# A change to a kernel

A Trainium2 kernel in raw Bass for eight cores. Each change is traced through the code before it is run; then its result is given, and at the end why.

## The inputs

From the reference program:

~~~python
kernel_name = 'mk_seq_postln_d1_jaxref_1024_58aef8'
def setup_inputs(seed: int = 0):
    np.random.seed(seed)
    _w = jnp.asarray
    def _L0_attn_setup():
        import jax, jax.numpy as jnp
        import numpy as np
        B, S, D, H = (2, 2048, 1024, 16)
        HD = D // H
        def _rope_cos_sin(seq_len, head_dim, base=10000.0):
            i = jnp.arange(head_dim // 2, dtype=jnp.float32)
            theta = base ** (-2.0 * i / head_dim)
            m = jnp.arange(seq_len, dtype=jnp.float32)
            ang = jnp.outer(m, theta)
            return (jnp.cos(ang), jnp.sin(ang))
        def _apply_rope(x, cos, sin):
            xr = x[..., 0::2]
            xi = x[..., 1::2]
            c = cos[None, :, None, :]
            s = sin[None, :, None, :]
            out_r = xr * c - xi * s
            out_i = xr * s + xi * c
            return jnp.stack([out_r, out_i], axis=-1).reshape(x.shape)
        key = jax.random.key(seed)
        ks = jax.random.split(key, 7)
        sc = 1.0 / np.sqrt(D)
        return {'x': jax.random.normal(ks[0], (B, S, D), dtype=jnp.float32), 'wq_w': jax.random.normal(ks[1], (D, D), dtype=jnp.float32) * sc, 'wq_b': jax.random.normal(ks[2], (D,), dtype=jnp.float32) * 0.01, 'wk_w': jax.random.normal(ks[3], (D, D), dtype=jnp.float32) * sc, 'wk_b': jax.random.normal(ks[4], (D,), dtype=jnp.float32) * 0.01, 'wv_w': jax.random.normal(ks[5], (D, D), dtype=jnp.float32) * sc, 'wv_b': jax.random.normal(ks[6], (D,), dtype=jnp.float32) * 0.01}
    _L0_attn_in = _L0_attn_setup()
    def _L0_ffn_setup():
        import jax, jax.numpy as jnp
        import numpy as np
        FP8_MAX = 448.0
        SCALE = 1.0
        _FP8_DTYPE = getattr(jnp, 'float8_e4m3fn', jnp.float16)
        def quantize_e4m3(t, scale):
            return jnp.clip(t / scale, -FP8_MAX, FP8_MAX).astype(_FP8_DTYPE)
        key = jax.random.key(seed)
        kx, kw = jax.random.split(key)
        B, N, C, F = (8, 4096, 1024, 1024)
        x = jax.random.normal(kx, (B, N, C), dtype=jnp.float32)
        weight = jax.random.normal(kw, (F, C), dtype=jnp.float32) * 0.02
        bias = jnp.zeros((F,), dtype=jnp.float32)
        return {'x': x, 'weight': weight, 'bias': bias}
    _L0_ffn_in = _L0_ffn_setup()
    _d = {
        "L0_attn_x": _L0_attn_in["x"],
        "L0_attn_wq_w": _L0_attn_in["wq_w"],
        "L0_attn_wq_b": _L0_attn_in["wq_b"],
        "L0_attn_wk_w": _L0_attn_in["wk_w"],
        "L0_attn_wk_b": _L0_attn_in["wk_b"],
        "L0_attn_wv_w": _L0_attn_in["wv_w"],
        "L0_attn_wv_b": _L0_attn_in["wv_b"],
        "L0_ffn_weight": _L0_ffn_in["weight"],
        "L0_ffn_bias": _L0_ffn_in["bias"],
    }
    _x0 = _d["L0_attn_x"]
    _d["L0_attn_x"] = jax.random.normal(jax.random.fold_in(jax.random.key(seed), 1), (8, 2048, 1024), dtype=_x0.dtype)
    del _x0
    return _d
~~~

## The kernel

This version passes the check below.

~~~python
import numpy as np
import ml_dtypes
import concourse.bass as bass
import concourse.mybir as mybir
from concourse.bass_utils import run_bass_kernel_spmd
from contextlib import ExitStack
F32 = mybir.dt.float32
BF16 = mybir.dt.bfloat16
F8 = mybir.dt.float8e4
AF = mybir.ActivationFunctionType
ALU = mybir.AluOpType
B, S, D, H, HD = 8, 2048, 1024, 16, 64
NT = S // 128
NC = D // 128
NP = H // 2
SHIFT = -8.0
EPS = 1e-5
SWAP = [k ^ 1 for k in range(32)]
NB = 32
NSTEP = NB * NT
SPLIT = 28
def block_of(b):
    if b < 16:
        return b // 8, (b % 8) // 2, b % 2
    if b < SPLIT:
        return 2 + b % 4 // 2, (b - 16) // 4, b % 2
    return 2 + b % 2, 3, (b - SPLIT) // 2
def q_block(p, c):
    return 8 * (p // 2) + 2 * c + p % 2 if p < 4 else 16 + 4 * c + p - 4
JOBS = []
JIDX = {}
FILL = {}
JEND = {}
MMS = {"K": 8, "Q": 8, "V": 16, "T": 4, "F": 8}
def place(job, n0, n1):
    j = len(JOBS)
    JOBS.append(job)
    JIDX[job] = j
    total = MMS[job[0]]
    lo = 0
    for n in range(n0, n1):
        hi = total * (n - n0 + 1) // (n1 - n0)
        if hi > lo:
            FILL.setdefault(n, []).append((j, lo, hi))
            lo = hi
    JEND[j] = n1 - 1
def place_run(jobs, n0, n1):
    ticks = 8 * len(jobs)
    t = 0
    for n in range(n0, n1):
        end = ticks * (n - n0 + 1) // (n1 - n0)
        while t < end:
            job, lo = jobs[t // 8], t % 8
            hi = min(8, lo + end - t)
            w = MMS[job[0]] // 8
            if lo == 0:
                JIDX[job] = len(JOBS)
                JOBS.append(job)
            j = JIDX[job]
            FILL.setdefault(n, []).append((j, lo * w, hi * w))
            t += hi - lo
            if hi == 8:
                JEND[j] = n
place(("K", 0, 0), -1, 0)
place(("Q", 0, 0), -1, 0)
for _n, _jobs in ((0, [("V", 0, 0), ("V", 0, 1)]), (1, [("K", 1, 0)]),
                  (2, [("Q", 1, 0), ("K", 0, 1)]), (3, [("V", 0, 2), ("V", 0, 3)]), (4, [("K", 1, 1)]),
                  (5, [("Q", 0, 1)]), (6, [("K", 0, 2)]), (7, [("V", 0, 4), ("V", 0, 5)]), (8, [("K", 1, 2)]),
                  (9, [("Q", 1, 1)]), (10, [("K", 0, 3)]), (11, [("V", 0, 6), ("V", 0, 7)]), (12, [("K", 1, 3)])):
    for _job in _jobs:
        place(_job, _n, _n + 1)
FIRST = len(JOBS)
_run = [("Q", _p, _c) for _c in (2, 3) for _p in (0, 1)]
for _g in (1, 2):
    _run += [("K", 2 * _g, _c) for _c in range(4)] + [("Q", 2 * _g, 0)] + [("V", _g, _i) for _i in range(8)]
    _run += [("K", 2 * _g + 1, _c) for _c in range(4)] + [("Q", 2 * _g + 1, 0)]
    if _g == 1:
        _run += [("Q", _p, _c) for _c in range(1, 4) for _p in (2, 3)]
place_run(_run, 13, 256)
_run = [("K", 6, _c) for _c in range(4)] + [("Q", 6, 0)] + [("V", 3, _i) for _i in range(8)]
_run += [("K", 7, _c) for _c in range(4)] + [("Q", 7, 0)]
place_run(_run, 256, 300)
place_run([("Q", _p, 1) for _p in range(4, 8)], 300, 322)
GROUPS = []
BN1, YQ, Y1, BN2, OUT, RS1, RS2 = {}, {}, {}, {}, {}, {}, {}
def at(table, n, what):
    table.setdefault(n, []).append(what)
def layernorm1(tiles, bn, rs, yq, y):
    GROUPS.append(tuple(tiles))
    at(RS1, rs, len(GROUPS) - 1)
    for k, t in enumerate(tiles):
        at(BN1, bn[k], t)
        at(YQ, yq[k], t)
        at(Y1, y[k], t)
def transpose(t, n):
    place(("T", t, 0), n, n + 1)
    place(("T", t, 1), n, n + 1)
def second(t, bn, rs, out):
    at(BN2, bn, t)
    at(RS2, rs, t)
    at(OUT, out, t)
layernorm1((0, 1), (322, 324), 327, (328, 329), (332, 336))
layernorm1((2, 3), (334, 339), 343, (345, 350), (347, 352))
layernorm1((4, 5), (386, 390), 393, (394, 400), (397, 404))
layernorm1((6, 7), (405, 409), 412, (414, 420), (416, 422))
layernorm1((8, 9), (450, 453), 456, (457, 461), (459, 463))
layernorm1((10, 11), (465, 469), 472, (473, 478), (475, 480))
layernorm1((12, 13), (483, 486), 489, (491, 496), (493, 498))
def tile(t, n, a, b):
    for half in range(2):
        place(("T", t + 1, half), n, n + a)
        place(("F", t, half), n + a, n + a + b)
        n += a + b
place(("Q", 4, 2), 323, 327)
place(("Q", 5, 2), 327, 331)
place(("T", 0, 0), 332, 334)
place(("T", 0, 1), 334, 336)
tile(0, 336, 2, 4)
tile(1, 348, 2, 4)
place(("Q", 6, 2), 360, 364)
tile(2, 364, 2, 4)
place(("Q", 7, 2), 376, 380)
place(("F", 3, 0), 380, 384)
place(("F", 3, 1), 385, 389)
place(("Q", 4, 3), 389, 394)
place(("Q", 5, 3), 394, 399)
place(("T", 4, 0), 399, 401)
place(("T", 4, 1), 401, 403)
tile(4, 403, 3, 4)
tile(5, 417, 3, 4)
place(("Q", 6, 3), 431, 435)
tile(6, 435, 3, 4)
place(("Q", 7, 3), 449, 454)
place(("F", 7, 0), 454, 458)
place(("F", 7, 1), 459, 463)
place(("T", 8, 0), 463, 465)
place(("T", 8, 1), 465, 467)
tile(8, 467, 2, 3)
tile(9, 477, 2, 3)
tile(10, 487, 1, 3)
tile(11, 496, 1, 3)
tile(12, 504, 1, 3)
place(("F", 13, 0), 514, 515)
place(("F", 13, 1), 515, 516)
for _t in range(12):
    _n = JEND[JIDX["F", _t, 1]]
    second(_t, _n + 1, _n + 4, _n + 6)
second(12, 512, 513, 517)
second(13, 518, 518, 519)
TAIL = 14
layernorm1((14, 15), (514, 514), 515, (516, 516), (518, 518))
for _t in (14, 15):
    transpose(_t, 518)
for _k, _t in enumerate((14, 15)):
    for _c2 in range(2):
        place(("F", _t, _c2), 519 + _k, 520 + _k)
    second(_t, 519 + _k, 519 + _k, 520 + _k)
NEND = 527
EVAC = {}
for _j in range(len(JOBS)):
    at(EVAC, JEND[_j], _j)
GROUP_OF = {t: gi for gi, ts in enumerate(GROUPS) for t in ts}
def on_act(j):
    kind = JOBS[j][0]
    return (j < FIRST and kind in "KQ") or (kind == "T" and JOBS[j][2] == 1)
def in_scores(j):
    return JOBS[j][0] == "T" and JOBS[j][1] >= TAIL
BANK, BEFORE = {}, {}
_turn = [j for j in range(len(JOBS)) if not in_scores(j)]
for _k, _j in enumerate(_turn):
    BANK[_j] = _k % 2
    BEFORE[_j] = _turn[_k - 2] if _k >= 2 else None
DVE_EVACS = np.cumsum([0 if on_act(j) else 1 for j in range(len(JOBS))]).tolist()
ACT_EVACS = np.cumsum([1 if on_act(j) else 0 for j in range(len(JOBS))]).tolist()
UNITS = [j for j, job in enumerate(JOBS) if job[0] in "KQ"]
UNIT = {JOBS[j]: u for u, j in enumerate(UNITS)}
PV_AT = {}
for _n in range(NSTEP + 2):
    _b, _kt = _n // NT, _n % NT
    if _b == 0 or _kt < 2 or _kt > 4 or _n >= NSTEP:
        PV_AT[_n] = [_n - 2] if _n >= 2 else []
    else:
        PV_AT[_n] = {2: [], 3: [_n - 3], 4: [_n - 3, _n - 2]}[_kt]
NORM_AT = {16 * (b + 1) + 1: b for b in range(NB)}
NRM_READ, NRM_DONE = [], []
for _b in range(NB):
    _base = NRM_DONE[-1] if _b else 0
    NRM_READ.append(_base + (3 if _b >= SPLIT else 2))
    NRM_DONE.append(NRM_READ[-1] + 1)
NQ = 16
QUANT_AT = {68 + 16 * (q // 2) + 6 * (q % 2): q for q in range(NQ)}
def needs(t):
    return 19 + 4 * (t // 4) if t < 12 else 29 + 2 * ((t - 12) // 2)
def build_nc():
    nc = bass.Bass("TRN2", target_bir_lowering=False)
    def hin(name, shape, dt=F32):
        return nc.dram_tensor(name, list(shape), dt, kind="ExternalInput").ap()
    x_h = hin("x", (4, 128, 4, D))
    xt_h = hin("xTc", (4, 128, NC, 512))
    wq_h = hin("wqg", (NP, 128, NC, 128))
    wk_h = hin("wkg", (NP, 128, NC, 128))
    wv_h = hin("wvg", (4, 128, NC, 256))
    wf_h = hin("wfh", (NQ, 128, 512))
    bq_h = hin("bq", (128, 8))
    bk_h = hin("bk", (128, 8))
    bv_h = hin("bvrep", (128, D))
    bf_h = hin("bfrep", (128, D))
    tab_h = hin("tab", (128, 4, 2, 512), BF16)
    eyb_h = hin("eyebf", (128, 128), BF16)
    out_h = nc.dram_tensor("out", [S, D], F32, kind="ExternalOutput").ap()
    base = 16512
    top = [base]
    def sb(name, shape, dt=F32, offset=None):
        size = int(np.prod(shape[1:])) * {F32: 4, BF16: 2, F8: 1}[dt]
        if offset is None:
            offset = top[0]
            top[0] += (size + 31) // 32 * 32
        return nc.alloc_sbuf_tensor_at(name, list(shape), dt, offset=offset)
    eyebf = sb("eyebf_s", (128, 128), BF16)
    eye8 = sb("eye8", (128, 128), F8)
    bq_s = sb("bq_s", (128, 8))
    bk_s = sb("bk_s", (128, 8))
    rc_s = sb("rc_s", (128, 8))
    bn = sb("bn", (128, 8, 12))
    mv = sb("mv", (128, 8, 2))
    lnv = sb("lnv", (128, 8))
    rstd = sb("rstd", (128, 8))
    xr = sb("xr", (128, NT, D))
    xT_at = top[0]
    xT = sb("xT", (128, 4, NC, 512), BF16)
    kT = sb("kT", (128, 2, 2, S), BF16)
    qT = sb("qT", (128, 8, 512), BF16)
    va = sb("va", (128, 2, NT, 260), BF16)
    tab = sb("tab_s", (128, 4, 2, 512), BF16)
    PT = sb("PT", (128, 4, 1024), BF16)
    wk = sb("wk", (128, 2, NC, 128), BF16)
    wq = sb("wq", (128, 4, NC, 128), BF16)
    wv = sb("wv", (128, NC, 256), BF16)
    wfq = sb("wfq", (128, NC, D), BF16)
    bv_s = sb("bv_s", (128, D))
    wst_at = top[0]
    wst = sb("wst", (128, 2, 512))
    w16 = sb("w16", (128, 512))
    w8 = sb("w8", (128, 3, 512), F8)
    wd = sb("wd", (128, 512), BF16)
    on_s = sb("on_s", (128, 512))
    raw = sb("raw", (128, 2, 512), BF16)
    t1 = sb("t1", (128, 512), BF16)
    t2 = sb("t2", (128, 512), BF16)
    t3 = sb("t3", (128, 512), BF16)
    assert top[0] <= 229344, top[0]
    zf = sb("zf", (128, 4, D), offset=xT_at)
    yqT = sb("yqT", (128, 2, NC, 128), BF16, offset=wst_at)
    yq8 = sb("yq8", (128, 2, D), F8, offset=wst_at + 4096)
    with ExitStack() as ctx:
        ps_sc = ctx.enter_context(nc.psum_tensor("ps_sc", [128, 2, 1024], F32))
        ps_pv = ctx.enter_context(nc.psum_tensor("ps_pv", [128, 2, 512], F32))
        ps_j = ctx.enter_context(nc.psum_tensor("ps_j", [128, 2, 512], F32))
        def sem(name):
            return ctx.enter_context(nc.semaphore(name))
        y_bias = sem("y_bias")
        ld_bias, ld_eye, ld_wv, ld_bvr = map(sem, ("ld_bias", "ld_eye", "ld_wv", "ld_bvr"))
        ld_bv0 = sem("ld_bv0")
        ld_tab = [sem("ld_tab%d" % c) for c in range(4)]
        ld_wk = [sem("ld_wk%d" % c) for c in range(2)]
        ld_wq = [sem("ld_wq%d" % c) for c in range(4)]
        ld_x0 = [sem("ld_x0_%d" % k) for k in range(2)]
        ld_x = [sem("ld_x%d" % c) for c in range(4)]
        ld_xr = [sem("ld_xr%d" % c) for c in range(4)]
        ld_wf = [sem("ld_wf%d" % c) for c in range(2)]
        ones_ok, eye8_ok, warm_ok = map(sem, ("ones_ok", "eye8_ok", "warm_ok"))
        job_mm, dve_out, act_out = map(sem, ("job_mm", "dve_out", "act_out"))
        rope = sem("rope")
        sc_done, exp_done, pv_done, nrm = map(sem, ("sc_done", "exp_done", "pv_done", "nrm"))
        wq_dve = sem("wq_dve")
        bn1, rs1, y_ok, yq_ok = map(sem, ("bn1", "rs1", "y_ok", "yq_ok"))
        bn2, rs2, o_ok = map(sem, ("bn2", "rs2", "o_ok"))
        st_out = [sem("st_out%d" % c) for c in range(4)]
        block = ctx.enter_context(nc.Block())
        def bank_of(j):
            if in_scores(j):
                _, t, half = JOBS[j]
                return ps_sc.ap()[:, t - TAIL, half * 512:half * 512 + 512]
            return ps_j.ap()[:, BANK[j], :]
        def evicted(e, j):
            if on_act(j):
                e.wait_ge(act_out, ACT_EVACS[j])
            else:
                e.wait_ge(dve_out, DVE_EVACS[j])
        def bank_free(e, j):
            if in_scores(j):
                e.wait_ge(exp_done, NSTEP)
            elif BEFORE[j] is not None:
                evicted(e, BEFORE[j])
        @block.sync
        def _(e):
            e.dma_start(out=bk_s[:], in_=bk_h).then_inc(ld_bias, 16)
            e.dma_start(out=bq_s[:], in_=bq_h).then_inc(ld_bias, 16)
            e.wait_ge(ld_wk[0], 16)
            e.dma_start(out=tab[:, 0], in_=tab_h[:, 0]).then_inc(ld_tab[0], 16)
            e.wait_ge(ld_wq[0], 16)
            e.dma_start(out=bv_s[:, 0:256], in_=bv_h[:, 0:256]).then_inc(ld_bv0, 16)
            e.wait_ge(ld_wq[1], 16)
            e.dma_start(out=tab[:, 1], in_=tab_h[:, 1]).then_inc(ld_tab[1], 16)
            e.wait_ge(ld_x[1], 16)
            e.dma_start(out=tab[:, 2], in_=tab_h[:, 2]).then_inc(ld_tab[2], 16)
            e.wait_ge(ld_x[2], 16)
            e.dma_start(out=tab[:, 3], in_=tab_h[:, 3]).then_inc(ld_tab[3], 16)
            e.wait_ge(ld_x[3], 16)
            e.dma_start(out=bv_s[:, 256:1024], in_=bv_h[:, 256:1024]).then_inc(ld_bvr, 16)
            e.dma_start(out=eyebf[:], in_=eyb_h).then_inc(ld_eye, 16)
            def load_wf(q):
                if q >= 2:
                    e.wait_ge(wq_dve, 6 * (q - 2) + 4)
                e.dma_start(out=wst[:, q % 2, :], in_=wf_h[q]).then_inc(ld_wf[q % 2], 16)
            e.wait_ge(sc_done, 40)
            load_wf(0)
            load_wf(1)
            for q in range(2, NQ):
                load_wf(q)
            for i in range(NT):
                e.wait_ge(o_ok, i + 1)
                e.dma_start(out=out_h[i * 128:(i + 1) * 128, :], in_=zf[:, i % 4, :]).then_inc(st_out[i % 4], 16)
            for c in range(4):
                e.wait_ge(st_out[c], 64)
        @block.gpsimd
        def _(e):
            e.dma_start(out=wk[:, 0], in_=wk_h[0]).then_inc(ld_wk[0], 16)
            for k in range(2):
                e.dma_start(out=xT[:, 0, 4 * k:4 * k + 4], in_=xt_h[0, :, 4 * k:4 * k + 4]).then_inc(ld_x0[k], 16)
            e.dma_start(out=wq[:, 0], in_=wq_h[0]).then_inc(ld_wq[0], 16)
            e.dma_start(out=wv[:], in_=wv_h[0]).then_inc(ld_wv, 16)
            e.dma_start(out=wk[:, 1], in_=wk_h[1]).then_inc(ld_wk[1], 16)
            e.dma_start(out=wq[:, 1], in_=wq_h[1]).then_inc(ld_wq[1], 16)
            e.memset(va.ap().rearrange("p b t (h d) -> p (b t h) d", d=65)[:, :, 64:65], 1.0).then_inc(ones_ok, 1)
            for c in range(1, 4):
                e.dma_start(out=xT[:, c], in_=xt_h[c]).then_inc(ld_x[c], 16)
            for c in range(4):
                e.dma_start(out=xr[:, 4 * c:4 * c + 4, :], in_=x_h[c]).then_inc(ld_xr[c], 16)
            def load_k(p):
                e.wait_ge(job_mm, JIDX["K", p - 2, 3] + 1)
                e.dma_start(out=wk[:, p % 2], in_=wk_h[p]).then_inc(ld_wk[p % 2], 16)
            def load_q(p):
                if p >= 4:
                    e.wait_ge(job_mm, JIDX["Q", p - 4, 3] + 1)
                e.dma_start(out=wq[:, p % 4], in_=wq_h[p]).then_inc(ld_wq[p % 4], 16)
            for g in range(1, 4):
                load_k(2 * g)
                e.wait_ge(job_mm, JIDX["V", g - 1, 7] + 1)
                e.dma_start(out=wv[:], in_=wv_h[g]).then_inc(ld_wv, 16)
                load_k(2 * g + 1)
                load_q(2 * g)
                load_q(2 * g + 1)
            for i in range(NT):
                e.wait_ge(y_ok, i + 1)
                if i:
                    e.wait_ge(y_bias, 16 * i)
                e.dma_start(out=xr[:, i, :], in_=bf_h, accum_op=ALU.add).then_inc(y_bias, 16)
        @block.tensor
        def _(e):
            e.wait_ge(ones_ok, 1)
            def job_part(j, lo, hi):
                job = JOBS[j]
                kind, total = job[0], MMS[job[0]]
                ps = bank_of(j)
                if lo == 0:
                    bank_free(e, j)
                if kind in "KQ":
                    _, p, c = job
                    w = wk[:, p % 2] if kind == "K" else wq[:, p % 4]
                    if lo == 0:
                        if kind == "K":
                            e.wait_ge(ld_wk[p % 2], 16 * (p // 2 + 1))
                        else:
                            e.wait_ge(ld_wq[p % 4], 16 * (p // 4 + 1))
                        if c:
                            e.wait_ge(ld_x[c], 16)
                    for cc in range(lo, hi):
                        if j == 0 and cc % 4 == 0:
                            e.wait_ge(ld_x0[cc // 4], 16)
                        i = e.matmul(ps, w[:, cc, :], xT[:, c, cc, :],
                                     start=(cc == 0), stop=(cc == NC - 1))
                elif kind == "V":
                    _, g, v = job
                    if lo == 0:
                        e.wait_ge(ld_wv, 16 * (g + 1))
                        if v >= 2:
                            e.wait_ge(ld_x[v // 2], 16)
                    for m in range(lo, hi):
                        st, cc = 2 * v + m // 8, m % 8
                        i = e.matmul(ps[:, (m // 8) * 256:(m // 8 + 1) * 256],
                                     xT[:, st // 4, cc, (st % 4) * 128:(st % 4 + 1) * 128], wv[:, cc, :],
                                     start=(m == 0), stop=(m == 15), skip_group_check=True)
                elif kind == "T":
                    _, t, half = job
                    if lo == 0:
                        e.wait_ge(yq_ok, t + 1)
                        e.wait_ge(eye8_ok, 1)
                    for m in range(lo, hi):
                        ct = 4 * half + m
                        i = e.matmul(ps[:, m * 128:(m + 1) * 128], yq8[:, t % 2, ct * 128:(ct + 1) * 128],
                                     eye8[:], start=True, stop=True)
                else:
                    _, t, c2 = job
                    if lo == 0:
                        evicted(e, JIDX["T", t, 0])
                        evicted(e, JIDX["T", t, 1])
                        e.wait_ge(wq_dve, 6 * NQ)
                    for cc in range(lo, hi):
                        i = e.matmul(ps, yqT[:, t % 2, cc, :], wfq[:, cc, c2 * 512:(c2 + 1) * 512],
                                     start=(cc == 0), stop=(cc == NC - 1))
                if hi == total:
                    i.then_inc(job_mm, 1)
            def scores(n):
                b, kt = n // NT, n % NT
                g, qc, hp = block_of(b)
                if n >= 2:
                    e.wait_ge(exp_done, n - 1)
                if b < SPLIT:
                    if kt == 0:
                        e.wait_ge(rope, 4 * (UNIT["Q", 2 * g + hp, qc] + 1))
                    if kt % 4 == 0 and qc == 0:
                        e.wait_ge(rope, 4 * (UNIT["K", 2 * g + hp, kt // 4] + 1))
                    for half in range(2):
                        r0 = half * 64
                        i = e.matmul(ps_sc[:, n % 2, half * 512:(half + 1) * 512],
                                     kT[r0:r0 + 64, g % 2, hp, kt * 128:(kt + 1) * 128],
                                     qT[r0:r0 + 64, q_block(2 * g + hp, qc) % 8, :],
                                     start=True, stop=True, tile_position=(r0, 0))
                else:
                    q0 = 256 * hp
                    if kt == 0:
                        e.wait_ge(rope, 4 * (UNIT["Q", 2 * g, qc] + 1))
                        e.wait_ge(rope, 4 * (UNIT["Q", 2 * g + 1, qc] + 1))
                    for m in range(4):
                        pr, half = m // 2, m % 2
                        r0 = half * 64
                        i = e.matmul(ps_sc[:, n % 2, half * 512 + pr * 256:half * 512 + pr * 256 + 256],
                                     kT[r0:r0 + 64, g % 2, pr, kt * 128:(kt + 1) * 128],
                                     qT[r0:r0 + 64, q_block(2 * g + pr, qc) % 8, q0:q0 + 256],
                                     start=True, stop=True, tile_position=(r0, 0))
                i.then_inc(sc_done, 1)
            def pv(n):
                b, kt = n // NT, n % NT
                g, qc, hp = block_of(b)
                e.wait_ge(exp_done, n + 1)
                if kt == 0 and b:
                    e.wait_ge(nrm, NRM_READ[b - 1])
                if kt % 2 == 0 and b in (0, 8, 16, 18):
                    evicted(e, JIDX["V", g, kt // 2])
                for half in range(2):
                    for t in range(4):
                        h = 2 * (hp if b < SPLIT else t // 2) + half
                        i = e.matmul(ps_pv[:, half, t * 65:t * 65 + 65],
                                     PT[:, n % 4, half * 512 + t * 128:half * 512 + (t + 1) * 128],
                                     va[:, g % 2, kt, h * 65:h * 65 + 65],
                                     start=(kt == 0 and t == 0), stop=(kt == NT - 1 and t == 3),
                                     skip_group_check=True)
                i.then_inc(pv_done, 1)
            for n in range(-1, NEND):
                if 0 <= n < NSTEP:
                    scores(n)
                for j, lo, hi in FILL.get(n, ()):
                    job_part(j, lo, hi)
                for m in PV_AT.get(n, ()):
                    pv(m)
        @block.scalar
        def _(e):
            def rstd_of(mv_sem, mv_count, s0, k, rs_sem, rs_count):
                e.wait_ge(mv_sem, mv_count)
                e.activation(lnv[:, s0:s0 + k], mv[:, s0:s0 + k, 1], AF.Ln, bias=EPS, scale=1.0).then_inc(rs_sem, 1)
                e.wait_ge(rs_sem, rs_count + 1)
                e.activation(rstd[:, s0:s0 + k], lnv[:, s0:s0 + k], AF.Exp, bias=0.0, scale=-0.5).then_inc(rs_sem, 1)
            e.wait_ge(warm_ok, 1)
            e.activation(lnv[:, 0:1], lnv[:, 0:1], AF.Exp, bias=0.0, scale=1.0)
            for n in range(-1, NEND):
                if 0 <= n < NSTEP:
                    e.wait_ge(sc_done, n + 1)
                    if n >= 4:
                        e.wait_ge(pv_done, n - 3)
                    e.activation(PT[:, n % 4, :], ps_sc[:, n % 2, :], AF.Exp,
                                 bias=SHIFT, scale=0.125).then_inc(exp_done, 1)
                for j in EVAC.get(n, ()):
                    if on_act(j):
                        e.wait_ge(job_mm, j + 1)
                        if JOBS[j][0] == "T":
                            _, t, half = JOBS[j]
                            if t >= 2:
                                e.wait_ge(job_mm, JIDX["F", t - 2, 1] + 1)
                            elif t == 0:
                                e.wait_ge(wq_dve, 6 * NQ)
                            e.activation(yqT.ap()[:, t % 2, 4 * half:4 * half + 4, :],
                                         bank_of(j).rearrange("p (c t) -> p c t", t=128),
                                         AF.Copy, bias=0.0, scale=1.0).then_inc(act_out, 1)
                        else:
                            kind, p, c = JOBS[j]
                            u = UNIT[JOBS[j]]
                            if u == 0:
                                e.wait_ge(ld_bias, 32)
                            if u >= 2:
                                e.wait_ge(rope, 4 * (u - 2) + 2)
                            bias_s = bk_s if kind == "K" else bq_s
                            e.activation(raw[:, u % 2, :], bank_of(j), AF.Identity,
                                         bias=bias_s[:, p:p + 1], scale=1.0).then_inc(act_out, 1)
                for gi in RS1.get(n, ()):
                    ts = GROUPS[gi]
                    rstd_of(bn1, 3 * (ts[-1] + 1), ts[0] % 4, len(ts), rs1, 2 * gi)
                for t in RS2.get(n, ()):
                    rstd_of(bn2, 3 * (t + 1), 4 + t % 4, 1, rs2, 2 * t)
        @block.vector
        def _(e):
            e.memset(lnv[:, 0:1], 0.0).then_inc(warm_ok, 1)
            def evac(j):
                job = JOBS[j]
                kind = job[0]
                ps = bank_of(j)
                e.wait_ge(job_mm, j + 1)
                if kind in "KQ":
                    _, p, c = job
                    u = UNIT[job]
                    e.wait_ge(rope, 4 * (u - 2) + 2)
                    bias_s = bk_s if kind == "K" else bq_s
                    e.tensor_scalar_add(raw[:, u % 2, :], ps, bias_s[:, p:p + 1]).then_inc(dve_out, 1)
                elif kind == "V":
                    _, g, v = job
                    if g == 0:
                        e.wait_ge(ld_bv0, 16)
                    else:
                        e.wait_ge(ld_bvr, 16)
                    if g >= 2:
                        e.wait_ge(pv_done, 128 * (g - 1))
                    e.wait_ge(ones_ok, 1)
                    dst = va.ap()[:, g % 2, 2 * v:2 * v + 2, :].rearrange("p t (h d) -> p t h d", d=65)[:, :, :, 0:64]
                    bv = bv_s.ap()[:, g * 256:(g + 1) * 256].rearrange("p (o h d) -> p o h d", o=1, d=64)
                    e.tensor_add(dst, ps.rearrange("p (t h d) -> p t h d", t=2, d=64),
                                 bv.to_broadcast([128, 2, 4, 64])).then_inc(dve_out, 1)
                elif kind == "T":
                    _, t, half = job
                    if t >= 2:
                        e.wait_ge(job_mm, JIDX["F", t - 2, 1] + 1)
                    elif t == 0:
                        e.wait_ge(wq_dve, 6 * NQ)
                    e.tensor_copy(yqT.ap()[:, t % 2, 4 * half:4 * half + 4, :],
                                  ps.rearrange("p (c t) -> p c t", t=128)).then_inc(dve_out, 1)
                else:
                    _, t, c2 = job
                    e.wait_ge(y_bias, 16 * (t + 1))
                    if t >= 4:
                        e.wait_ge(st_out[t % 4], 16 * (t // 4))
                    e.tensor_add(zf[:, t % 4, c2 * 512:(c2 + 1) * 512], ps,
                                 xr[:, t, c2 * 512:(c2 + 1) * 512]).then_inc(dve_out, 1)
            def rope_unit(u):
                kind, p, c = JOBS[UNITS[u]]
                g = p // 2
                evicted(e, UNITS[u])
                e.wait_ge(ld_tab[c], 16)
                if u >= 1:
                    e.wait_ge(rope, 4 * u)
                e.tensor_mul(t1[:], raw[:, u % 2, :], tab[:, c, 0, :]).then_inc(rope, 1)
                e.tensor_mul(t2[:], raw[:, u % 2, :], tab[:, c, 1, :]).then_inc(rope, 1)
                e.wait_ge(rope, 4 * u + 2)
                e.stream_shuffle(t3.ap().bitcast(F32), t2.ap().bitcast(F32),
                                 mask=SWAP).then_inc(rope, 1)
                e.wait_ge(rope, 4 * u + 3)
                if kind == "K":
                    if g >= 2:
                        e.wait_ge(sc_done, 128 * (g - 1))
                    dst = kT[:, g % 2, p % 2, c * 512:(c + 1) * 512]
                else:
                    if g >= 1:
                        e.wait_ge(sc_done, 16 * (q_block(p, c) - 7))
                    dst = qT[:, q_block(p, c) % 8, :]
                e.tensor_add(dst, t1[:],
                             t3[:]).then_inc(rope, 1)
            def norm(b):
                g, qc, hp = block_of(b)
                k = NRM_DONE[b - 1] if b else 0
                rc = rc_s.ap().rearrange("p (h t one) -> p h t one", h=2, one=1)
                acc = ps_pv.ap()[:, :, 0:260].rearrange("p h (t d) -> p h t d", d=65)
                e.wait_ge(pv_done, (b + 1) * NT)
                if b:
                    e.wait_ge(nrm, k)
                e.reciprocal(rc, acc[:, :, :, 64:65]).then_inc(nrm, 1)
                e.wait_ge(nrm, k + 1)
                if b < SPLIT:
                    on = on_s.ap().rearrange("p (h t d) -> p h t d", h=2, t=4)
                    e.tensor_mul(on, acc[:, :, :, 0:64], rc.to_broadcast([128, 2, 4, 64])).then_inc(nrm, 1)
                    e.wait_ge(nrm, k + 2)
                    e.wait_ge(ld_xr[qc], 16)
                    c0 = (4 * g + 2 * hp) * 64
                    xsl = xr.ap()[:, qc * 4:qc * 4 + 4, c0:c0 + 128].rearrange("p t (h d) -> p h t d", h=2)
                    e.tensor_add(xsl, xsl, on).then_inc(nrm, 1)
                else:
                    on = on_s.ap().rearrange("p (q r h d) -> p h r q d", q=2, r=2, h=2)
                    for h in range(2):
                        e.tensor_mul(on[:, h], acc[:, h, :, 0:64].rearrange("p (r q) d -> p r q d", r=2),
                                     rc[:, h].rearrange("p (r q) one -> p r q one", r=2).to_broadcast(
                                         [128, 2, 2, 64])).then_inc(nrm, 1)
                    e.wait_ge(nrm, k + 3)
                    t0 = 12 + 2 * hp
                    xsl = xr[:, t0:t0 + 2, g * 256:(g + 1) * 256]
                    e.tensor_add(xsl, xsl, on_s.ap().rearrange("p (q c) -> p q c", q=2)).then_inc(nrm, 1)
            def quant(q):
                w = wst[:, q % 2, :]
                k = 6 * q
                e.wait_ge(ld_wf[q % 2], 16 * (q // 2 + 1))
                if q:
                    e.wait_ge(wq_dve, k)
                e.tensor_scalar(w16[:], w, 0.0625, 28.0, ALU.mult, ALU.min).then_inc(wq_dve, 1)
                e.tensor_scalar(w8[:, 0, :], w, 1.0, -1.0, ALU.min, ALU.max, saturate=False).then_inc(wq_dve, 1)
                e.wait_ge(wq_dve, k + 1)
                e.tensor_scalar(w8[:, 1, :], w16[:], -28.0, 1.0, ALU.max, ALU.mult,
                                saturate=False).then_inc(wq_dve, 1)
                e.tensor_scalar(w8[:, 2, :], w16[:], 0.0625, -0.0625, ALU.min, ALU.max,
                                saturate=False).then_inc(wq_dve, 1)
                e.wait_ge(wq_dve, k + 4)
                e.tensor_sub(wd[:], w8[:, 1, :], w8[:, 2, :]).then_inc(wq_dve, 1)
                e.wait_ge(wq_dve, k + 5)
                e.scalar_tensor_tensor(wfq[:, q // 2, (q % 2) * 512:(q % 2 + 1) * 512], wd[:], 16.0, w8[:, 0, :],
                                       ALU.mult, ALU.add).then_inc(wq_dve, 1)
            def bn_tile(src, slot, done, count):
                e.bn_stats(bn[:, slot, 0:6], src[:, 0:512]).then_inc(done, 1)
                e.bn_stats(bn[:, slot, 6:12], src[:, 512:1024]).then_inc(done, 1)
                e.wait_ge(done, count + 2)
                e.bn_aggr(mv[:, slot, :], bn[:, slot, :]).then_inc(done, 1)
            def fp8(i):
                s = i % 4
                e.wait_ge(rs1, 2 * (GROUP_OF[i] + 1))
                if i >= 2:
                    e.wait_ge(job_mm, JIDX["T", i - 2, 1] + 1)
                else:
                    e.wait_ge(wq_dve, 6 * NQ)
                e.tensor_scalar(yq8[:, i % 2, :], xr[:, i, :], mv[:, s, 0:1], rstd[:, s:s + 1],
                                ALU.subtract, ALU.mult, saturate=False).then_inc(yq_ok, 1)
            def first_norm(i):
                s = i % 4
                e.wait_ge(yq_ok, i + 1)
                e.tensor_scalar(xr[:, i, :], xr[:, i, :], mv[:, s, 0:1], rstd[:, s:s + 1],
                                ALU.subtract, ALU.mult).then_inc(y_ok, 1)
            late = []
            for n in range(-1, NEND):
                for j in EVAC.get(n, ()):
                    if not on_act(j):
                        evac(j)
                    if j in UNITS:
                        late.append(UNITS.index(j))
                if n in NORM_AT:
                    norm(NORM_AT[n])
                if n < 16 or n >= NSTEP or n % 16 not in (15, 0):
                    for u in late:
                        rope_unit(u)
                    late = []
                if n == 38:
                    e.wait_ge(ld_eye, 16)
                    e.tensor_copy(eye8[:], eyebf[:], saturate=False).then_inc(eye8_ok, 1)
                if n in QUANT_AT:
                    quant(QUANT_AT[n])
                for i in BN1.get(n, ()):
                    e.wait_ge(nrm, NRM_DONE[needs(i)])
                    if i >= 4:
                        e.wait_ge(y_ok, i - 3)
                    bn_tile(xr[:, i, :], i % 4, bn1, 3 * i)
                for i in YQ.get(n, ()):
                    fp8(i)
                for i in Y1.get(n, ()):
                    first_norm(i)
                for i in BN2.get(n, ()):
                    evicted(e, JIDX["F", i, 1])
                    if i >= 4:
                        e.wait_ge(o_ok, i - 3)
                    bn_tile(zf[:, i % 4, :], 4 + i % 4, bn2, 3 * i)
                for i in OUT.get(n, ()):
                    s = 4 + i % 4
                    e.wait_ge(rs2, 2 * (i + 1))
                    e.tensor_scalar(zf[:, i % 4, :], zf[:, i % 4, :], mv[:, s, 0:1], rstd[:, s:s + 1],
                                    ALU.subtract, ALU.mult).then_inc(o_ok, 1)
    return nc
def _host_prep(L0_attn_wq_w, L0_attn_wq_b, L0_attn_wk_w, L0_attn_wk_b,
               L0_attn_wv_w, L0_attn_wv_b, L0_ffn_weight, L0_ffn_bias):
    def columns(w, width):
        a = np.asarray(w).T.reshape(NC, 128, D // width, width)
        return np.ascontiguousarray(a.transpose(2, 1, 0, 3))
    wqg = columns(L0_attn_wq_w, 128)
    wkg = columns(L0_attn_wk_w, 128)
    wvg = columns(L0_attn_wv_w, 256)
    wfT = np.asarray(L0_ffn_weight).T.reshape(NC, 128, 2, 512)
    wfh = np.ascontiguousarray(wfT.transpose(0, 2, 1, 3).reshape(NQ, 128, 512))
    bq = np.ascontiguousarray(np.asarray(L0_attn_wq_b).reshape(8, 128).T)
    bk = np.ascontiguousarray(np.asarray(L0_attn_wk_b).reshape(8, 128).T)
    bvrep = np.ascontiguousarray(np.broadcast_to(np.asarray(L0_attn_wv_b)[None, :], (128, D)))
    bfrep = np.ascontiguousarray(np.broadcast_to(np.asarray(L0_ffn_bias)[None, :], (128, D)))
    i = np.arange(HD // 2, dtype=np.float32)
    theta = (np.float32(10000.0) ** (np.float32(-2.0) * i / np.float32(HD))).astype(np.float32)
    m = np.arange(S, dtype=np.float32)
    ang = np.outer(m, theta).astype(np.float32)
    d = np.arange(128) % HD
    cos = np.cos(ang).astype(np.float32).T[d // 2].reshape(128, 4, 512)
    sign = np.where(d % 2 == 0, np.float32(1.0), np.float32(-1.0))[:, None, None]
    sin = sign * np.sin(ang).astype(np.float32).T[d // 2].reshape(128, 4, 512)
    tab = np.ascontiguousarray(np.stack([cos, sin], axis=2).astype(ml_dtypes.bfloat16))
    eyebf = np.eye(128, dtype=ml_dtypes.bfloat16)
    return dict(wqg=wqg, wkg=wkg, wvg=wvg, wfh=wfh, bq=bq, bk=bk, bvrep=bvrep, bfrep=bfrep,
                tab=tab, eyebf=eyebf)
def kernel(L0_attn_x, L0_attn_wq_w, L0_attn_wq_b, L0_attn_wk_w, L0_attn_wk_b,
           L0_attn_wv_w, L0_attn_wv_b, L0_ffn_weight, L0_ffn_bias):
    shared = _host_prep(L0_attn_wq_w, L0_attn_wq_b, L0_attn_wk_w, L0_attn_wk_b,
                        L0_attn_wv_w, L0_attn_wv_b, L0_ffn_weight, L0_ffn_bias)
    x = np.asarray(L0_attn_x, dtype=np.float32)
    nc = build_nc()
    in_maps = []
    for b in range(B):
        m = dict(shared)
        m["x"] = np.ascontiguousarray(x[b].reshape(4, 4, 128, D).transpose(0, 2, 1, 3))
        m["xTc"] = np.ascontiguousarray(x[b].reshape(4, 512, NC, 128).transpose(0, 3, 2, 1))
        in_maps.append(m)
    res = run_bass_kernel_spmd(nc, in_maps, core_ids=list(range(B)))
    out = np.stack([np.asarray(r["out"]) for r in res.results], axis=0)
    return out.astype(np.float32)
~~~

## The check

Each version is built for the chip and then run in the instruction-level simulator with its race detector on. The run must end, and the outputs must be finite and agree with the reference within bounds. A version can fail by a data race, a semaphore race, a deadlock, NaN or inf, wrong values, a read of memory that it has not written, or a refusal by the build. The simulator fills memory that was never written with NaN and refuses most reads of bytes that still belong to an earlier tile.

## Change 1, to the kernel above

~~~diff
--- before.py
+++ after.py
@@ -156,6 +156,17 @@
         place(("F", _t, _c2), 519 + _k, 520 + _k)
     second(_t, 519 + _k, 519 + _k, 520 + _k)
 NEND = 527
+for _n in range(16, NSTEP, 2):
+    _parts = FILL.pop(_n, []) + FILL.pop(_n + 1, [])
+    _one = []
+    for _j, _lo, _hi in _parts:
+        if _one and _one[-1][0] == _j:
+            _one[-1] = (_j, _one[-1][1], _hi)
+        else:
+            _one.append((_j, _lo, _hi))
+        JEND[_j] = max(JEND[_j], _n + 1) if JEND[_j] in (_n, _n + 1) else JEND[_j]
+    if _one:
+        FILL[_n + 1] = _one
 EVAC = {}
 for _j in range(len(JOBS)):
     at(EVAC, JEND[_j], _j)
@@ -174,13 +185,21 @@
 ACT_EVACS = np.cumsum([1 if on_act(j) else 0 for j in range(len(JOBS))]).tolist()
 UNITS = [j for j, job in enumerate(JOBS) if job[0] in "KQ"]
 UNIT = {JOBS[j]: u for u, j in enumerate(UNITS)}
-PV_AT = {}
-for _n in range(NSTEP + 2):
-    _b, _kt = _n // NT, _n % NT
-    if _b == 0 or _kt < 2 or _kt > 4 or _n >= NSTEP:
-        PV_AT[_n] = [_n - 2] if _n >= 2 else []
+PV_PRE, PV_POST = {}, {}
+for _m in range(NSTEP - 2):
+    _b, _kt = _m // NT, _m % NT
+    if _b and _kt == 0:
+        at_pre, at_post = [], [_m + 3, _m + 4]
+    elif _b and _kt == 1:
+        at_pre, at_post = [_m + 3], [_m + 3]
+    elif _b and _kt == 2:
+        at_pre, at_post = [_m + 3], [_m + 3]
     else:
-        PV_AT[_n] = {2: [], 3: [_n - 3], 4: [_n - 3, _n - 2]}[_kt]
+        at_pre, at_post = [_m + 2], [_m + 2]
+    for _n in at_pre:
+        PV_PRE.setdefault(_n, []).append(_m)
+    for _n in at_post:
+        PV_POST.setdefault(_n, []).append(_m)
 NORM_AT = {16 * (b + 1) + 1: b for b in range(NB)}
 NRM_READ, NRM_DONE = [], []
 for _b in range(NB):
@@ -271,7 +290,7 @@
         ones_ok, eye8_ok, warm_ok = map(sem, ("ones_ok", "eye8_ok", "warm_ok"))
         job_mm, dve_out, act_out = map(sem, ("job_mm", "dve_out", "act_out"))
         rope = sem("rope")
-        sc_done, exp_done, pv_done, nrm = map(sem, ("sc_done", "exp_done", "pv_done", "nrm"))
+        sc_done, exp_done, pv_half, pv_done, nrm = map(sem, ("sc_done", "exp_done", "pv_half", "pv_done", "nrm"))
         wq_dve = sem("wq_dve")
         bn1, rs1, y_ok, yq_ok = map(sem, ("bn1", "rs1", "y_ok", "yq_ok"))
         bn2, rs2, o_ok = map(sem, ("bn2", "rs2", "o_ok"))
@@ -440,30 +459,59 @@
                                      qT[r0:r0 + 64, q_block(2 * g + pr, qc) % 8, q0:q0 + 256],
                                      start=True, stop=True, tile_position=(r0, 0))
                 i.then_inc(sc_done, 1)
-            def pv(n):
+            def pv_ready(n):
                 b, kt = n // NT, n % NT
-                g, qc, hp = block_of(b)
                 e.wait_ge(exp_done, n + 1)
                 if kt == 0 and b:
                     e.wait_ge(nrm, NRM_READ[b - 1])
                 if kt % 2 == 0 and b in (0, 8, 16, 18):
-                    evicted(e, JIDX["V", g, kt // 2])
+                    evicted(e, JIDX["V", block_of(b)[0], kt // 2])
+            def pv_matmul(n, half, t, r0, rows, first, last):
+                b, kt = n // NT, n % NT
+                g, qc, hp = block_of(b)
+                h = 2 * (hp if b < SPLIT else t // 2) + half
+                return e.matmul(ps_pv[:, half, t * 65:t * 65 + 65],
+                                PT[r0:r0 + rows, n % 4, half * 512 + t * 128:half * 512 + (t + 1) * 128],
+                                va[r0:r0 + rows, g % 2, kt, h * 65:h * 65 + 65],
+                                start=(kt == 0 and t == 0 and first), stop=(kt == NT - 1 and t == 3 and last),
+                                skip_group_check=True, tile_position=(r0, 0))
+            passes, seconds = {}, {}
+            def pv_pass(n, swap):
+                done = n in passes
+                passes[n] = True
+                if not done:
+                    pv_ready(n)
+                for t in range(4):
+                    pv_matmul(n, swap, t, 0, 64, not done, done)
+                    i = pv_matmul(n, 1 - swap, t, 64, 64, not done, done)
+                if done:
+                    seconds[n] = True
+                    i.then_inc(pv_done, 1)
+                else:
+                    i.then_inc(pv_half, 1)
+            def passes_before(n):
+                e.wait_ge(pv_half, len(passes))
+                if seconds:
+                    e.wait_ge(pv_done, len(seconds))
+            def pv(n):
+                pv_ready(n)
                 for half in range(2):
                     for t in range(4):
-                        h = 2 * (hp if b < SPLIT else t // 2) + half
-                        i = e.matmul(ps_pv[:, half, t * 65:t * 65 + 65],
-                                     PT[:, n % 4, half * 512 + t * 128:half * 512 + (t + 1) * 128],
-                                     va[:, g % 2, kt, h * 65:h * 65 + 65],
-                                     start=(kt == 0 and t == 0), stop=(kt == NT - 1 and t == 3),
-                                     skip_group_check=True)
+                        i = pv_matmul(n, half, t, 0, 128, True, True)
                 i.then_inc(pv_done, 1)
             for n in range(-1, NEND):
+                for m in PV_PRE.get(n, ()):
+                    pv_pass(m, n % 2)
                 if 0 <= n < NSTEP:
                     scores(n)
+                if n in PV_POST:
+                    passes_before(n)
+                for m in PV_POST.get(n, ()):
+                    pv_pass(m, 1 - n % 2)
+                if n in (NSTEP, NSTEP + 1):
+                    pv(n - 2)
                 for j, lo, hi in FILL.get(n, ()):
                     job_part(j, lo, hi)
-                for m in PV_AT.get(n, ()):
-                    pv(m)
         @block.scalar
         def _(e):
             def rstd_of(mv_sem, mv_count, s0, k, rs_sem, rs_count):
~~~

### Trace

**Step 1. The hunks.**
- Hunk 1: after `NEND`, entries of `FILL` for an even step 16..510 are folded into the following odd step, and `JEND` follows. It touches job timing, hence `EVAC`.
- Hunk 2: `PV_AT` becomes `PV_PRE` and `PV_POST`, with two visits for each m in 0..509.
- Hunk 3: new semaphore `pv_half`.
- Hunk 4: each PV tick is split into two 64-row passes on `ps_pv`, with `passes_before` waiting between them. `pv(n)` remains for m = 510 and 511. PV now precedes the fills of its step.

**Step 2. Do both passes together form the full product?**
A pass issues `pv_matmul(n, swap, t, 0, 64, ...)` and `pv_matmul(n, 1 - swap, t, 64, 64, ...)`. The other pass must have the opposite swap.
- Ordinary m: PRE at m+2 uses `n % 2`, POST at m+2 uses `1 - n % 2`. Opposite.
- kt 0, b = 1 (m = 16): POST at 19 gives swap 0 and POST at 20 gives swap 1. Opposite.
- kt 1 (m = 17): PRE and POST at 20. kt 2 (m = 18) and kt 3 (m = 19): both at 21.
- Last, m = 509: both at 511.

So each half receives rows 0..63 and rows 64..127 exactly once. `PT` and `va` start at the same partition, 0 or 64, and `scores` already uses row tiles of that form.

**Step 3. Are the accumulation bits right?**
`start=(kt == 0 and t == 0 and first)` fires once in each bank in the first pass: row tile 0 on bank `swap`, row tile 64 on the other. Each output covers 128 partitions, so per the Trainium skill on PSUM the whole bank's bits are cleared. Ranges t = 1..3 then find clear bits and overwrite. The second pass has `first` false and adds. At step 20 the PRE of m = 17 lands between the two passes of m = 16; it only adds, after both clears. The order of addends is immaterial.

**Step 4. Can two row tiles write one bank at once?**
The Trainium skill forbids different row tiles in one bank at the same time. Inside a pass the two tiles hold different banks. From POST(n) to PRE(n+1) the swap is `1 - n % 2` and `(n+1) % 2`, which are equal, so each tile stays in its bank.
Around a block edge: POST 17 has swap 0, POST 19 has 0, PRE 20 has 0.
The mapping turns only between PRE and POST of one step, where `e.wait_ge(pv_half, len(passes))` and `e.wait_ge(pv_done, len(seconds))` stand.

First trip, n = 2: PRE of m = 0 makes `passes` 1, the wait is for `pv_half` 1, then POST. At n = 20: 17 first passes (m = 0..16) plus m = 17 make 18, and `seconds` is 16. Both counts are exactly what has been issued.
The increment sits on the last matmul, in row tile 64. Does it cover the last matmul of row tile 0? Matmuls complete in program order according to the tensor-engine page, so it does.

The tail: POST 511 puts row tile 64 in bank 1. `pv(510)` uses all rows and starts in bank 0, after the full-row fill of 511 and four matmuls before it touches bank 1. Its row groups include those of the earlier writers and completion is in order, so no overlap is found.

**Step 5. Counters and the `PT` slots.**
Second passes run in m order: 16, 17 at step 20 and 18, 19 at step 21, so `pv_done` k still means m < k is finished. The total is 510 + 2 = 512, which `norm(31)` needs.
exp(20) overwrites slot 0 after `pv_done >= 17`, that is m = 16 finished at POST 20. POST 20 follows scores(20) and needs only exp(17), so no circle. PRE 21 needs exp(19), and scores(21) needs `exp_done` 20, which is also exp(19). PRE 22 needs exp(20), released by POST 20.

**Step 6. PV against `norm`.**
m = 16b first runs at 16b+3 with `e.wait_ge(nrm, NRM_READ[b - 1])`. `norm(b-1)` is at DVE step 16b+1 and waits for `pv_done` 16b, completed by POST 16b+1, which precedes that step's fills. The start-flag matmuls therefore follow the PSUM reads.

**Step 7. Does folding break job order or the bank turn?**
`FILL.pop(_n) + FILL.pop(_n + 1)` keeps ascending j, and parts of one job join with contiguous lo..hi. `JEND` stays monotone, so `DVE_EVACS` and `ACT_EVACS` still count correctly. A third job in one step would wait for the first's eviction at the same step, which those engines reach after that job's `job_mm`.

**Step 8. Could a rope now come too late?**
Rope is deferred at n % 16 of 15 or 0, so an end at 14 moved to 15 is the hazard: PE would sit in scores(16b) while DVE runs the rope only at 16b+1.
Ends: Q(2,0) 60, K(3,3) 123, Q(3,0) 129 for step 144; Q(2,1) about 134 for 160; K(4,3) 182 and Q(4,0) 187 for 256; K(6,3) 265 and Q(6,0) 268 for 288; Q(7,0) 299 for 304; Q(4,1) 305 for 320.
Q(5,3) does go from 398 to 399, so its rope moves to 401, but block 28 begins at 448. No unit is caught.
Is `raw` safe? `evac` waits for rope of u−2. The fastest run has one job per 2.44 steps, so at most one unit is deferred at step 15 before the next eviction at step 1.

**Step 9. V availability.**
PV now precedes its step's fills. V(0,2), from step 3, is needed at 6; V(0,7), from 11, at 16. V(1,7) ends near 102 for 130, V(2,7) near 229 for 258, V(3,7) at 287 for 304. None depends on a later fill.

**Step 10. LayerNorm waits.**
`fp8(i)` needs T(i−2,1): step 345 against 335, 414 against 403, 478 against 473, 496 against 491. T(4,0) at 399 follows yq 394, and T(5,0) at 403 follows 400.
BN2 keeps the old end plus 1; an even end moves to that very step, where `evac` runs first in the DVE loop. F(12,1) ends at 511 and its BN2 is at 512. Waits for `st_out` look back four tiles, e.g. F(12,0) evicts at 507 against OUT(8) at 482.

**Step 11. Weighing.**
No circle, lost wait or wrong addend appears. The riskiest access is the bank exchange between row tiles at each POST, closed by `e.wait_ge(pv_half, len(passes))`. What remains is whether the checker accepts row-tiled accumulation exactly as traced. The forecast is a pass.

Verdict before the run: it passes the check (chance of passing: 83 in 100).

### Result

The version passed the check. It also gave the right result on a Trainium2 chip.

## Why change 1 passed

A near version failed with a data race:

~~~text
PsumBankConflict: PSUM bank conflict (core 0): PE WRITE(ps_pv) and the earlier PE WRITE(ps_pv) both use PSUM bank 5, partitions 0-31, and nothing orders them: the earlier instruction is PE instruction #68 and engine PE is only synchronized with PE instructions through #34. PSUM collision: two Tensor Engine matmuls from different row tiles (stationary operands at SBUF partitions 64 and 0, tiling mode 64x128) write the same PSUM bank quadrant (partitions 0-127 and 0-127) without ordering. The PE array runs different row tiles of one tiling mode concurrently; on trn2 this is NRT error 1004 (PSUM_COLLISION) at 4 or more fp32 columns per matmul and silently wrong sums at 1-2 columns.
[cut]
~~~

From that version to this one:

~~~diff
--- before.py
+++ after.py
@@ -291,5 +291,5 @@
         job_mm, dve_out, act_out = map(sem, ("job_mm", "dve_out", "act_out"))
         rope = sem("rope")
-        sc_done, exp_done, pv_done, nrm = map(sem, ("sc_done", "exp_done", "pv_done", "nrm"))
+        sc_done, exp_done, pv_half, pv_done, nrm = map(sem, ("sc_done", "exp_done", "pv_half", "pv_done", "nrm"))
         wq_dve = sem("wq_dve")
         bn1, rs1, y_ok, yq_ok = map(sem, ("bn1", "rs1", "y_ok", "yq_ok"))
@@ -476,5 +476,5 @@
                                 start=(kt == 0 and t == 0 and first), stop=(kt == NT - 1 and t == 3 and last),
                                 skip_group_check=True, tile_position=(r0, 0))
-            passes = {}
+            passes, seconds = {}, {}
             def pv_pass(n, swap):
                 done = n in passes
@@ -486,5 +486,12 @@
                     i = pv_matmul(n, 1 - swap, t, 64, 64, not done, done)
                 if done:
+                    seconds[n] = True
                     i.then_inc(pv_done, 1)
+                else:
+                    i.then_inc(pv_half, 1)
+            def passes_before(n):
+                e.wait_ge(pv_half, len(passes))
+                if seconds:
+                    e.wait_ge(pv_done, len(seconds))
             def pv(n):
                 pv_ready(n)
@@ -498,4 +505,6 @@
                 if 0 <= n < NSTEP:
                     scores(n)
+                if n in PV_POST:
+                    passes_before(n)
                 for m in PV_POST.get(n, ()):
                     pv_pass(m, 1 - n % 2)
~~~

The change splits the contraction of `pv` into row tiles at partitions 0 and 64, each writing 260 columns of one bank of `ps_pv` per pass. Inside `pv_pass` they hold different banks. From POST of a step to PRE of the next the swap is equal, so each tile stays in its bank.

The exchange lies between PRE(n) and POST(n): `pv_pass(m, n % 2)` then `pv_pass(m, 1 - n % 2)`. At n = 2 the row tile at 64 writes half 1, then the row tile at 0 writes half 1.

The deciding rule is on the PSUM page and in the message: different row tiles may not write one bank at the same time, and software must synchronise them. `passes_before(n)` does so with `e.wait_ge(pv_half, len(passes))` and the `pv_done` wait. At n = 2 it asks for `pv_half` 1, raised by the last matmul of PRE. Matmuls complete in program order, so that increment covers both tiles.

The near version has neither the increment on first passes nor the wait. Its message names exactly this: row tiles 64 and 0, bank 5, nothing ordering them. With `ps_sc` filling four banks first, bank 5 is likely half 1 of `ps_pv`, and the pair is likely the exchange at n = 2.

The trace in hindsight. The forecast was right. Step 4 decided it: it placed the exchange of banks between PRE and POST and found the two waits, with counts that recount correctly (`pv_half` 1 at n = 2; 18 and 16 at n = 20). Two steps name wrong step numbers without harm to the verdict. Step 9 gives 130 and 258 as the steps that need the V tiles, but by step 6 blocks 8 and 16 begin their passes at 131 and 259, and V(1,7) and V(2,7) themselves are needed only at 144 and 272. Step 8 lists Q(2,0) under step 144, though block 8 needs it at 128; its end at 60 is early enough for either. The job ends of step 8 recount as the values before folding; folding moves the even ones up by one, and only Q(5,3), 398 to 399, reaches a deferred step, with its rope at 401 before block 28 at 448. The doubt left in step 11, whether the checker accepts accumulation split over row tiles, is settled by the pass. The right result on the chip supports steps 3 and 4 there as well.

To carry over. When a matmul's contraction is split into row tiles of one tiling mode that swap PSUM banks, find each point where a bank passes from one row tile to the other and check that a completion wait or an explicit drain stands there; TensorE issue order alone does not separate them.
